# A change to a kernel

A Trainium2 kernel in raw Bass. Each change is traced through the code before it is run; then its result is given, and at the end why.

## The inputs

The reference program's inputs, by name, type and shape:

~~~text
x: float32 [4, 512, 256]
ctx_1024: float32 [4, 512, 256]
g_xattn: float32 [1]
g_ffn: float32 [1]
L0_xattn_Wq: float32 [256, 256]
L0_xattn_bq: float32 [256]
L0_xattn_Wk: float32 [256, 256]
L0_xattn_bk: float32 [256]
L0_xattn_Wv: float32 [256, 256]
L0_xattn_bv: float32 [256]
L0_xattn_Wf: float32 [16, 64]
L0_xattn_bf: float32 [64]
L0_xattn_Wo: float32 [256, 256]
L0_xattn_bo: float32 [256]
L0_ffn_index_b: int32 [512]
L0_ffn_index_t: int32 [512]
L0_ffn_sw1: float32 [128, 256]
L0_ffn_sb1: float32 [128]
L0_ffn_sw2: float32 [128, 256]
L0_ffn_sb2: float32 [128]
L0_ffn_sw3: float32 [256, 128]
L0_ffn_sb3: float32 [256]
L0_ffn_s_ln_g: float32 [128]
L0_ffn_s_ln_b: float32 [128]
L0_ffn_sg_w: float32 [1, 256]
L0_ffn_sg_b: float32 [1]
L0_ffn_eg_w: float32 [8, 256]
L0_ffn_eg_b: float32 [8]
L0_ffn_exp_bias: float32 [8]
L0_ffn_ew1: float32 [8, 128, 256]
L0_ffn_eb1: float32 [8, 128]
L0_ffn_ew2: float32 [8, 128, 256]
L0_ffn_eb2: float32 [8, 128]
L0_ffn_ew3: float32 [8, 256, 128]
L0_ffn_eb3: float32 [8, 256]
L0_ffn_sel_ln_g: float32 [128]
L0_ffn_sel_ln_b: float32 [128]
~~~

## The kernel

This version passes the check below. Parts that the changes do not touch are left out, as marked.

~~~python
from contextlib import ExitStack
import concourse.bass as bass
from concourse import mybir
P = 128
F32 = mybir.dt.float32
F32R = mybir.dt.float32r
BF16 = mybir.dt.bfloat16
I32 = mybir.dt.int32
U32 = mybir.dt.uint32
ALU = mybir.AluOpType
ACT = mybir.ActivationFunctionType
AX_X = mybir.AxisListType.X
LN_EPS = 1e-5
ATT_EPS = 1e-8
def flamingo_block(nc, x, ctx_t, w_q, w_k, w_v, w_o, w_f_diag, rows_a, rows_b, cols, sw12, sw3, w_gate, ew, eb, index,
                   ident, out):
    NB, S, D = 4, 512, x.shape[1]
    N = NB * S
    T = S // P
    KD = D // P
    HD, FD = 16, w_f_diag.shape[1] // 2
    PAIRS = D // (2 * HD)
    PG = PAIRS // KD
    H = sw3.shape[0]
    E = w_gate.shape[1] - 1
    EP = E // 2
    MT = index.shape[2]
    M = MT * P
    EC = ew.shape[1]
    ECB = EC // NB
    assert 2 * FD == P and H == P and PG == 4 and T == 4 and MT == 4 and KD == 2 and ECB * NB == EC
# ... lines 32 to 37 stand in the diff
        return a.rearrange("(g p) d -> p g d", p=P)
    def by_k(a):
        return a.rearrange("(k p) n -> p k n", p=P)
    with ExitStack() as ctx:
        def sb(name, shape, dt=F32):
            return ctx.enter_context(nc.sbuf_tensor(name, shape, dt))
        def sb_split(name, shape):
            return sb(name + "_hi", shape, F32R), sb(name + "_lo", shape, F32R)
        def sem(name):
            return ctx.enter_context(nc.semaphore(name))
# ... lines 48 to 51 left out
        ew2 = sb_split("ews", [P, EC, 512])
        rows_sb = sb("rows_sb", [P, rows_a.shape[1]])
        rows2_sb = sb("rows2_sb", [P, rows_b.shape[1]])
        cols_sb = sb("cols_sb", [P, cols.shape[1]])
# ... lines 56 to 64 left out
        eb3p = sb("eb3p", [3 * E, 512], BF16)
        eb_st = sb("eb_st", [3 * E, 512])
        neg_half = sb("neg_half", [P, 16])
        att_eps = sb("att_eps", [P, 1])
        tanh_g = sb("tanh_g", [P, 2])
        table = sb("table", [P, 1])
        tbo = sb("tbo", [P, D])
        xs = sb("xs", [P, NB * T, D])
        x1 = xs
        ctx_sb = sb("ctx_sb", [P, KD, S])
# ... lines 75 to 78 left out
        nm_cur = sb("nm_cur", [P, T])
        rs_cur = sb("rs_cur", [P, T])
        xn = sb("xn", [P, T, D])
        xnT2 = sb_split("xnT", [P, KD, S])
# ... lines 83 to 94 left out
        aT2 = ctx2
        ew_st = sb("ew_st", [P, ECB, 512])
# ... lines 97 to 103 left out
        sg, hu, hz, zn = (kf[:, 0, 512 * 0:512 * 1], kf[:, 0, 512:1024], kf[:, 1, 0:512], kf[:, 1, 512:1024])
        sg, hu, hz, zn = (a.rearrange("p (t h) -> p t h", t=T) for a in (sg, hu, hz, zn))
        sh2 = (kf[:, 2, :].rearrange("p (t d) -> p t d", t=T), kTf[:].rearrange("p k (n d) -> p (k n) d", d=D))
        yo2 = (kf[:, 3, :].rearrange("p (t d) -> p t d", t=T), qTf[:].rearrange("p k (n d) -> p (k n) d", d=D))
# ... lines 108 to 129 stand in the diff
        sidx = sb("sidx", [P, MT], U32)
        stg = sb("stg", [P, MT, 6])
        mvg = sb("mvg", [P, MT, 2])
        veg = sb("veg", [P, MT])
        nmg = sb("nmg", [P, MT])
        rsg = sb("rsg", [P, MT])
# ... lines 136 to 142 left out
        oh = sb("oh", [P, MT, E])
        oh3 = sb("oh3", [P, MT, 3, E], BF16)
        top = sb("top", [P, MT])
# ... lines 146 to 160 stand in the diff
            return b[:].rearrange("p (t d) -> p t d", t=4)
        in_wk, in_ctx_a, in_ctx_b, in_ctx, in_wv, in_x0, in_x, in_cols, in_rows, in_id, in_wq, in_wf, in_wo, in_ffn, in_moe, in_wg, in_idx, in_ew = (
            sem(n) for n in ("in_wk", "in_ctx_a", "in_ctx_b", "in_ctx", "in_wv", "in_x0", "in_x", "in_cols", "in_rows", "in_id", "in_wq",
                             "in_wf", "in_wo", "in_ffn", "in_moe", "in_wg", "in_idx", "in_ew"))
        x1_stored, xg_in, shg_in, scattered = (sem(n) for n in ("x1_stored", "xg_in", "shg_in", "scattered"))
        sh_stored = (sem("sh_stored_even"), sem("sh_stored_odd"))
        out_stored = (sem("out_stored_even"), sem("out_stored_odd"))
        consts_ready, tanh_ready, tbo_ready, bf_consts, parts, bf3_step = (
# ... lines 169 to 171 left out
        x_cur_in, cur_ready, held, pool_held, act_held = (
            sem(n) for n in ("x_cur_in", "cur_ready", "held", "pool_held", "act_held"))
        (w_hi, w_lo, ctx0_hi, ctx_hi, ctx_ready, ew_hi, ew_lo, kT_ready, xnT_hi, xnT_ready, qT_ready,
         aT_hi, aT_ready) = (
            sem(n) for n in ("w_hi", "w_lo", "ctx0_hi", "ctx_hi", "ctx_ready", "ew_hi", "ew_lo", "kT_ready",
                             "xnT_hi", "xnT_ready", "qT_ready", "aT_hi", "aT_ready"))
        pe_k, pe_v, pe_xt, pe_q, pe_kf, pe_qf, pe_kv, pe_kvt, pe_den, pe_num, pe_wo = (
            sem(n) for n in ("pe_k", "pe_v", "pe_xt", "pe_q", "pe_kf", "pe_qf", "pe_kv", "pe_kvt", "pe_den", "pe_num", "pe_wo"))
        (xn_ready, xb_ready, v_ready, kf_act, kf_dve, qf_act, qf_dve, kvs_ready, kvd_zero, kvd_ready,
         num_ready, den_ready, rden_ready, at_ready, x1_ready) = (
            sem(n) for n in ("xn_ready", "xb_ready", "v_ready", "kf_act", "kf_dve",
# ... lines 183 to 188 stand in the diff
         zn_ready, z_hi, zT_ready, sh_ready, yo_ready) = (
            sem(n) for n in ("sg_ready", "hu_ready", "hz_ready", "st3_ready",
                             "mv3_ready", "ve3_ready", "rs3_ready", "zn_ready", "z_hi", "zT_ready", "sh_ready",
                             "yo_ready"))
        idx_step, idx_ready, dve_g, rsg_ready, xgn_ready, pe_xgt, xgT_hi, xgT_ready, pe_gate, gate_added, sc_ready = (
            sem(n) for n in ("idx_step", "idx_ready", "dve_g", "rsg_ready", "xgn_ready", "pe_xgt", "xgT_hi", "xgT_ready",
                             "pe_gate", "gate_added", "sc_ready"))
        rank_ready, route_step, dif_ready, swt_ready, oh_ready, oh3_ready, pe_oht, ohT_ready, pe_eb, ebs_ready = (
# ... lines 197 to 209 stand in the diff
        def row2(a, n):
            return rows2_sb[:, a:a + n]
        def col(a):
# ... lines 213 to 218 stand in the diff
            a = stage[:, n, :]
            return a.rearrange("p (k n) -> p k n", k=like.shape[1]) if len(like.shape) == 3 else a[:, 0:like.shape[1]]
# ... lines 221 to 278 left out
        def _(pe):
            def mm3(dst, lhs, rhs, start, stop):
                pe.matmul(dst, lhs[0], rhs[0], start=start, stop=False)
                pe.matmul(dst, lhs[1], rhs[0], start=False, stop=False)
                return pe.matmul(dst, lhs[0], rhs[1], start=False, stop=stop)
            def cut(pair, *at):
                return tuple(a[at] for a in pair)
# ... lines 286 to 412 left out
            def bias(dst, at_):
                pe.matmul(dst, ones3[:], bias3[:, at_:at_ + 256], start=True, stop=False)
            def ffn_up(b, n):
                for t in (2 * n, 2 * n + 1):
                    dst = halves(bank[6 + n])[:, t % 2, :]
# ... lines 418 to 421 left out
            def up_again(b):
# ... lines 423 to 426 left out
                for n in range(2):
                    pe.wait_ge(hz_ready, 2 * b - 1 + n)
                    ffn_up(b, n)
            def z_t(b):
                if b:
                    pe.wait_ge(z_hi, b)
                pe.wait_ge(zn_ready, 4 * b + 4)
# ... lines 434 to 448 stand in the diff
            pe.wait_ge(w_lo, W_SW3)
            pe.wait_ge(bf_consts, 3)
            pe.wait_ge(parts, 5)
# ... lines 452 to 477 left out
            def expert_up(t, j):
                if t and j < 2:
                    pe.wait_ge(h_pick, 4 * (t - 1) + 2 * j + 2)
                elif t:
                    pe.wait_ge(h_part, 4 * (t - 1) + 2 * j - 2)
                for k in range(KD):
                    last = mm3(bank[j][:], cut(xgT2, ALL, k, tok(t)), cut(ew2, ALL, k * EP + j), k == 0, k == KD - 1)
                last.then_inc(pe_hm, 1)
# ... lines 486 to 492 stand in the diff
                    pe.wait_ge(zm_hi, t)
                else:
# ... lines 495 to 548 stand in the diff
                st, w, s_, v = SPLITS[n]
                act.wait_ge(s_, v)
                act.activation(w[0][:], st, ACT.Copy).then_inc(w_hi, 1)
            def split_evac(dst, m, src, hi_sem, b=None):
                kw = {} if b is None else {"bias": b}
# ... lines 554 to 638 left out
            def rows_hi(n):
                for k in range(KD):
                    act.wait_ge(pe_xt, 2 * n + 1 + k)
                    act.activation(ffn_rows2[n - NB][0][:, k, :], bank[k][:], ACT.Copy).then_inc(xnT_hi, 1)
            def gate_sigmoid(b, n, first=False):
                act.wait_ge(pe_h, 2 * b + 1 + n)
# ... lines 645 to 660 stand in the diff
            num_copies(NB - 1)
            gate_sigmoid(0, 1, True)
            output_hi(NB - 1, 0, 2 * NB)
# ... lines 664 to 679 stand in the diff
                act.activation(full[:, k, :], bank[k][:], ACT.Copy).then_inc(xg_full, 1)
            for k in range(KD):
                act.activation(xgT2[0][:, k, :], bank[k][:], ACT.Copy).then_inc(xgT_hi, 1)
# ... lines 683 to 738 stand in the diff
                return dve.tensor_tensor(dst, whole, hi.bitcast(F32), ALU.subtract).then_inc(done, 1)
            def stats(src, st, mv, n, st_sem, mv_sem, total, by_register):
                for t in range(n):
                    last = dve.bn_stats(st[:, t, :], src(t))
                last.then_inc(st_sem, 1)
                aggregate(st, mv, n, st_sem, mv_sem, total, total, by_register)
            def aggregate(st, mv, n, st_sem, mv_sem, st_total, mv_total, by_register):
# ... lines 746 to 766 left out
            def link(sem_, ins):
                step[0] += 1
                ins.then_inc(sem_, 1)
                dve.wait_ge(sem_, step[0])
# ... lines 771 to 838 left out
            def attention(b, first):
# ... lines 840 to 878 left out
                src = bank[0][:].rearrange("p (n g d) -> p (n g) d", n=2 * KD, g=PG)
                dst = kvd[:].rearrange("p n g d -> p (n g) d")
                for a in range(2):
                    dve.tensor_copy(dst[64 * a:64 * a + 64, :, HD * a:HD * a + HD],
                                    src[64 * a:64 * a + 64, :, HD * a:HD * a + HD]).then_inc(kvd_ready, 1)
                if b == 0:
# ... lines 885 to 930 stand in the diff
            output_lo(NB - 1)
# ... lines 932 to 943 stand in the diff
            swiglu_stats(2)
            step[0] = 0
            dve.wait_ge(xg_in, 16 * MT)
            for t in range(MT):
                last = dve.bn_stats(stg[:, t, :], xg[:, t, :])
            link(dve_g, last)
# ... lines 950 to 962 stand in the diff
                dve.wait_ge(xg_full, k + 1)
# ... lines 964 to 966 left out
            dve.tensor_tensor(lg[:], bank[5][:, 0:MT * (E + 1)].rearrange("p (t e) -> p t e", t=MT),
                              bc(row2(R_GB, E + 1), MT), ALU.add).then_inc(gate_added, 1)
# ... lines 969 to 977 left out
            dve.tensor_tensor(oh[:], eq[:], bcl(m2[:], E), ALU.is_equal).then_inc(oh_ready, 1)
            dve.wait_ge(oh_ready, 1)
            for r in range(3):
                last = dve.tensor_copy(oh3[:, :, r, :], oh[:])
            last.then_inc(oh3_ready, 1)
# ... lines 983 to 1049 stand in the diff
            def norm_prepare(n):
                if n < NB:
                    pool.wait_ge(mv1_ready, n + 1)
                    mv = mv1[:, n * T:n * T + T, :]
                else:
                    pool.wait_ge(mv2_ready, n - NB + 1)
                    mv = mv2[:, (n - NB) * T:(n - NB) * T + T, :]
# ... lines 1057 to 1090 left out
            def attention(b, first):
# ... lines 1092 to 1104 left out
                rows = bass.ds(b * T, T)
# ... lines 1106 to 1114 left out
                if b == 1:
                    pool.wait_ge(in_id, 16)
                    pool.tensor_copy(ident_bf[:], ident_sb[:]).then_inc(bf_consts, 1)
                    pool.tensor_copy(ones3[:], pm_sb[:, 0:1].to_broadcast([P, P])).then_inc(bf_consts, 1)
                    pool.wait_ge(in_moe, 64)
                    bias_parts(row2(R_SB, 2 * H + D), bias3[:], part_st[:], pm_sb[:, 1:2], pm_sb[:, 2:3], 0)
                elif b == 2:
                    bias_parts(eb_st[:], eb3p[:], part_st[0:3 * E, :], pm_sb[0:3 * E, 3:4], pm_sb[0:3 * E, 4:5], 5)
# ... lines 1123 to 1130 stand in the diff
            def rows_low(n):
                for m in range(KD):
# ... lines 1133 to 1147 left out
            rs3_pow(0)
            z_low(0)
            pool.wait_ge(x1_stored, 16 * NB)
            pool.wait_ge(idx_ready, 1)
# ... lines 1152 to 1184 stand in the diff
                    pool.wait_ge(shg_in, 16 * MT)
                pool.tensor_scalar(base[:, t, :], shg[:, t, :], cw[:, 1, t:t + 1], 0.0, ALU.mult, ALU.add)\
                    .then_inc(base_step, 1)
                pool.wait_ge(base_step, t + 1)
                pool.tensor_tensor(base[:, t, :], base[:, t, :], xg[:, t, :], ALU.add).then_inc(base_ready, 1)
            def scatter(t):
# ... lines 1191 to 1194 left out
                pool.indirect_dma_start(out, bass.IndirectOffsetOnAxis(ap=sidx[:, t:t + 1], axis=0), fin[:, t, :], None,
                                        bounds_check=N - 1, oob_is_err=False).then_inc(scattered, 16)
            def gather_shared(t):
# ... lines 1198 to 1230 stand in the diff
def kernel(**inputs):
    import numpy as np
# ... lines 1233 to 1236 left out
    NB, S, D = a["x"].shape
    HD, FD = a["Wf"].shape
    E, H = a["eb1"].shape
    M = a["index_b"].shape[0]
# ... lines 1241 to 1243 left out
    rows_a = np.concatenate([a["bv"], a["bf"], a["bo"], a["g_xattn"], a["g_ffn"]])[None, :]
    rows_b = np.concatenate([a["sb1"], a["sb2"], a["sb3"], a["eg_b"], a["sg_b"], a["exp_bias"]])[None, :]
    part = np.arange(P)
    part_mask = np.stack([part < 3, -1 * (part >= 1), -1 * (part >= 2), -1 * (part >= E), -1 * (part >= 2 * E),
# ... lines 1248 to 1254 stand in the diff
    arrays = {
        "x": a["x"].reshape(NB * S, D),
        "ctx_t": a["ctx_1024"].reshape(NB * S, D).T,
# ... lines 1258 to 1274 left out
~~~

## The check

Each version is built for the chip and then run in the instruction-level simulator with its race detector on. The run must end, and the outputs must be finite and agree with the reference within bounds. A version can fail by a data race, a semaphore race, a deadlock, NaN or inf, wrong values, a read of memory that it has not written, or a refusal by the build. The simulator fills memory that was never written with NaN and refuses most reads of bytes that still belong to an earlier tile.

## Change 1, to the kernel above

~~~diff
--- before.py
+++ after.py
@@ -32,6 +32,7 @@
     R_BV, R_BF, R_BO, R_GX = 0, D, D + FD, 2 * D + FD
     R_SB, R_GB, R_XB = 0, 2 * H + D, 2 * H + D + E + 1
     C_BQ, C_BK, C_BF, C_SG, C_SB, C_EG, C_EB, C_PM, C_ROW_BF = 0, 2, 4, 5, 6, 7, 8, 9, 17
+    C_PAIR = C_ROW_BF + FD
     scratch_x1 = nc.dram_tensor("scratch_x1", (N, D), F32).ap()
     scratch_sh = nc.dram_tensor("scratch_sh", (N, D), F32).ap()
     def by_tile(a):
@@ -108,22 +109,28 @@
         z_full = (kf_sum[:, 0:S], kf_sum[:, S:2 * S])
         zT2 = tuple(tuple(a[:, n, :] for a in aT2) for n in range(2))
         st3 = sb("st3", [P, T, 6])
-        mv3 = sb("mv3", [P, T, 2])
+        mv3 = sb("mv3", [P, NB * T, 2])
         ve3 = sb("ve3", [P, T])
         nm3 = sb("nm3", [P, T])
         rs3 = sb("rs3", [P, T])
+        nr3 = sb("nr3", [P, T])
+        nr_cur = sb("nr_cur", [P, T])
+        nrg = sb("nrg", [P, MT])
         xg, shg = (qf[:, 2 * n:2 * n + 2, :].rearrange("p a n -> p (a n)").rearrange("p (t d) -> p t d", t=MT)
                    for n in range(2))
         ebs = qf[:, 4:8, :]
         xgn, base, fin = xs[:, 0:4, :], xs[:, 4:8, :], xs[:, 8:12, :]
-        acc_h, acc_y = xs[:, 12:16, :], ctx_sb[:].rearrange("p k (n d) -> p (k n) d", d=D)
+        acc_h = xgn
         part_h = (x_cur[:], at[:].rearrange("p k (n d) -> p (k n) d", d=D))
-        part_y = (xn[:], ew_st[:, 0:2, :].rearrange("p k (n d) -> p (k n) d", d=D))
+        mask = ew_st[:].rearrange("p c n -> p (c n)").bitcast(BF16)[:, 0:EP * M].rearrange("p (j m) -> p j m", j=EP)
         ffn_rows2 = (xnT2, kT2, xnT2, kT2)
         xgT2 = kT2
         sgm, hum, hzm, znm = (vv[:, n, :].rearrange("p (i h) -> p i h", i=2) for n in range(4))
         zfm = kf_sum[:, S:S + 2 * P].rearrange("p (i q) -> p i q", i=2)
-        zTm2 = tuple(a[:, 1, :].rearrange("p (i q) -> p i q", q=P) for a in aT2)
+        zhm, zlm = (a[:, 0, 0:2 * P].rearrange("p (i q) -> p i q", q=P) for a in xnT2)
+        zTm2 = tuple(a[:].rearrange("p i (j q) -> p i j q", q=P) for a in aT2)
+        pair_bf = eb_st[:, 256:512].bitcast(BF16).rearrange("p (j q) -> p j q", j=EP)
+        par = sb("par", [P, MT, 2])
         idx_i = sb("idx_i", [P, 2, MT], I32)
         idf = sb("idf", [P, 8, MT])
         gidx = sb("gidx", [P, MT], U32)
@@ -146,15 +153,14 @@
         dif = sb("dif", [P, MT])
         swt = sb("swt", [P, 2, MT])
         cw = sb("cw", [P, 2, MT])
-        ohT = sb("ohT", [3 * E, MT, P], BF16)
+        ohT = eb_st[:, 0:256].bitcast(BF16).rearrange("p (t q) -> p t q", t=MT)
         stm = sb("stm", [P, MT, 6])
         mvm = sb("mvm", [P, MT, 2])
         vem = sb("vem", [P, MT])
-        nmm = sb("nmm", [P, MT])
+        nrm = sb("nrm", [P, MT])
         rsm = sb("rsm", [P, MT])
         bank = [ctx.enter_context(nc.psum_tensor(f"bank{i}", [P, 512], F32)) for i in range(8)]
-        down_bank = [bank[n] for n in (5, 6, 7, 5, 6, 7, 5, 6, 0, 1, 2, 3, 5, 6, 7, 0)]
-        down_before = [max((v for v in range(u) if down_bank[v] is down_bank[u]), default=None) for u in range(16)]
+        down_bank = (bank[6], bank[7])
         def halves(b):
             return b[:].rearrange("p (t d) -> p t d", t=2)
         def quarters(b):
@@ -183,6 +189,9 @@
                              "qf_act", "qf_dve", "kvs_ready", "kvd_zero", "kvd_ready", "num_ready", "den_ready", "rden_ready", "at_ready",
                              "x1_ready"))
         st2_ready, mv2_ready = (sem(n) for n in ("st2_ready", "mv2_ready"))
+        pair_ready, par_ready, pe_mask, mask_ready, rs3_step, g_step, last_ready, m_step, zlm_ready, y_done, mvm_ready = (
+            sem(n) for n in ("pair_ready", "par_ready", "pe_mask", "mask_ready", "rs3_step", "g_step", "last_ready", "m_step",
+                             "zlm_ready", "y_done", "mvm_ready"))
         pe_h, pe_zt, pe_y, rows_lo_ready = (sem(n) for n in ("pe_h", "pe_zt", "pe_y", "rows_lo_ready"))
         last_xn_ready = sem("last_xn_ready")
         (sg_ready, hu_ready, hz_ready, st3_ready, mv3_ready, ve3_ready, rs3_ready,
@@ -197,13 +206,12 @@
             sem(n) for n in ("rank_ready", "route_step", "dif_ready", "swt_ready", "oh_ready", "oh3_ready", "pe_oht",
                              "ohT_ready", "pe_eb", "ebs_ready"))
         cw_ready, base_step = sem("cw_ready"), sem("base_step")
-        (h_pick, h_two, h_half, y_pick, y_two, y_half, f_step) = (
-            sem(n) for n in ("h_pick", "h_two", "h_half", "y_pick", "y_two", "y_half", "f_step"))
-        h_sum, y_sum, xg_full = sem("h_sum"), sem("y_sum"), sem("xg_full")
+        h_pick, h_two, h_half, h_sum, xg_full, y_step = (
+            sem(n) for n in ("h_pick", "h_two", "h_half", "h_sum", "xg_full", "y_step"))
         (pe_hm, h_part, hs_ready, sgm_ready, dve_m, ve_m_ready, rsm_ready, znm_ready, pe_ztm, zm_hi, zTm_ready,
-         pe_ym, y_part, base_ready, fin_ready) = (
+         pe_ym, base_ready, fin_ready) = (
             sem(n) for n in ("pe_hm", "h_part", "hs_ready", "sgm_ready", "dve_m", "ve_m_ready", "rsm_ready", "znm_ready",
-                             "pe_ztm", "zm_hi", "zTm_ready", "pe_ym", "y_part", "base_ready", "fin_ready"))
+                             "pe_ztm", "zm_hi", "zTm_ready", "pe_ym", "base_ready", "fin_ready"))
         block = ctx.enter_context(nc.Block())
         def row(a, n):
             return rows_sb[:, a:a + n]
@@ -213,6 +221,8 @@
             return cols_sb[:, a:a + 1]
         def bc(a, n):
             return a.unsqueeze(1).to_broadcast([P, n, a.shape[1]])
+        def bc4(a):
+            return a.unsqueeze(1).to_broadcast([P, EP, P])
         def bcl(a, n):
             return a.unsqueeze(2).to_broadcast([P, a.shape[1], n])
         def staged(n, like):
@@ -434,15 +444,15 @@
                 for t in range(T):
                     last = pe.transpose(bank[4][:, t * P:(t + 1) * P], zn[:, t, :], ident_sb[:])
                 last.then_inc(pe_zt, 1)
-            def ffn_down(b, pairs=(0, 1)):
+            def ffn_down(b, first_bank=2):
                 pe.wait_ge(zT_ready, b + 1)
                 pe.wait_ge(x1_ready, 2 * NB)
-                for n in pairs:
+                for n in range(2):
                     if b:
                         pe.wait_ge(sh_ready, 2 * b - 1 + n)
                         pe.wait_ge(yo_ready, 2 * b - 1 + n)
                     for t in (2 * n, 2 * n + 1):
-                        dst = halves(bank[2 + n])[:, t % 2, :]
+                        dst = halves(bank[first_bank + n])[:, t % 2, :]
                         bias(dst, R_SB + 2 * H)
                         last = mm3(dst, cut(zT2[b % 2], ALL, tok(t)), cut(sw3_2, ALL), False, True)
                     last.then_inc(pe_y, 1)
@@ -486,7 +496,16 @@
             def expert_bias(t):
                 if t:
                     pe.wait_ge(ebs_ready, t)
-                pe.matmul(bank[7][:], ohT[:, t, :], eb3p[:], start=True, stop=True).then_inc(pe_eb, 1)
+                pe.matmul(bank[5][:], ohT[:, t, :], eb3p[:], start=True, stop=True).then_inc(pe_eb, 1)
+            def expert_mask(j):
+                if j == 0:
+                    pe.wait_ge(pair_ready, 1)
+                if j < 2:
+                    pe.wait_ge(yo_ready, 2 * NB - 1 + j)
+                else:
+                    pe.wait_ge(mask_ready, j - 1)
+                pe.matmul(bank[6 + j % 2][:], pair_bf[:, j, :], eb_st[:, 0:256].bitcast(BF16), start=True, stop=True)\
+                    .then_inc(pe_mask, 1)
             def z_expert_t(t):
                 pe.wait_ge(znm_ready, t + 1)
                 if t:
@@ -495,54 +514,57 @@
                     pe.wait_ge(z_hi, NB)
                 pe.transpose(bank[4][:, 0:P], znm[:, t % 2, :], ident_sb[:]).then_inc(pe_ztm, 1)
             def expert_down(t):
-                pe.wait_ge(zTm_ready, t + 1)
+                pe.wait_ge(zTm_ready, 2 * t + 2)
+                if t < 2:
+                    pe.wait_ge(mask_ready, 3 + t)
+                else:
+                    pe.wait_ge(y_done, t - 1)
                 for j in range(EP):
-                    u = EP * t + j
-                    if down_before[u] is not None:
-                        before, jb = down_before[u] // EP, down_before[u] % EP
-                        if jb < 2:
-                            pe.wait_ge(y_pick, 4 * before + 2 * jb + 2)
-                        else:
-                            pe.wait_ge(y_part, 4 * before + 2 * jb - 2)
-                    elif t and j == 0:
-                        pe.wait_ge(h_pick, 4 * MT)
-                        pe.wait_ge(h_part, 4 * MT)
-                    mm3(down_bank[u][:], cut(zTm2, ALL, t % 2), cut(ew2, ALL, KD * EP + j), True, True)\
-                        .then_inc(pe_ym, 1)
-                    if j == 1 and t + 1 < MT:
-                        z_expert_t(t + 1)
+                    last = mm3(down_bank[t % 2][:], cut(zTm2, ALL, t % 2, j), cut(ew2, ALL, KD * EP + j), j == 0, j == EP - 1)
+                last.then_inc(pe_ym, 1)
             pe.wait_ge(xgT_ready, KD)
             pe.wait_ge(ew_lo, EC)
-            for j in range(2):
+            for j in range(EP):
+                if j >= 2:
+                    pe.wait_ge(yo_ready, 2 + j - 1)
                 expert_up(0, j)
-            ffn_down(2)
+            pe.wait_ge(hz_ready, 2 * NB)
+            ffn_down(2, 6)
             z_t(NB - 1)
+            pe.wait_ge(gate_added, 1)
             pe.wait_ge(oh3_ready, 1)
-            pe.wait_ge(hz_ready, 2 * NB)
-            bank7_bf = bank[7][:].bitcast(BF16)
+            bank5_bf = bank[5][:].bitcast(BF16)
             for t in range(MT):
-                last = pe.transpose(bank7_bf[0:3 * E, t * P:(t + 1) * P], oh3[:, t, :, :].rearrange("p r e -> p (r e)"),
+                last = pe.transpose(bank5_bf[0:3 * E, t * P:(t + 1) * P], oh3[:, t, :, :].rearrange("p r e -> p (r e)"),
                                     ident_bf[:])
             last.then_inc(pe_oht, 1)
-            ffn_down(NB - 1)
+            expert_up(1, 0)
             pe.wait_ge(parts, 10)
             pe.wait_ge(ohT_ready, 1)
             expert_bias(0)
-            for j in range(2, EP):
-                pe.wait_ge(yo_ready, 2 * NB - 1 + j - 2)
-                expert_up(0, j)
-                expert_bias(j - 1)
-            expert_up(1, 0)
-            expert_bias(MT - 1)
-            for j in range(1, EP):
-                expert_up(1, j)
-            pe.wait_ge(ebs_ready, MT)
+            expert_up(1, 1)
+            ffn_down(NB - 1, 6)
+            expert_bias(1)
+            expert_up(1, 2)
+            expert_bias(2)
+            expert_up(1, 3)
+            expert_bias(3)
+            for j in range(2):
+                expert_mask(j)
             z_expert_t(0)
-            for t in range(MT):
-                if t + 2 < MT:
-                    for j in range(EP):
-                        expert_up(t + 2, j)
-                expert_down(t)
+            for j in range(EP):
+                expert_up(2, j)
+                if j < 2:
+                    expert_mask(2 + j)
+            expert_down(0)
+            z_expert_t(1)
+            for j in range(EP):
+                expert_up(3, j)
+            expert_down(1)
+            z_expert_t(2)
+            expert_down(2)
+            z_expert_t(3)
+            expert_down(3)
         @block.scalar
         def _(act):
             def weight_hi(n):
@@ -645,16 +667,36 @@
                 if not first:
                     act.wait_ge(hz_ready, 2 * b)
                 act.activation(sg[:, 2 * n:2 * n + 2, :], halves(bank[6 + n])[:, :, 0:H], ACT.Sigmoid).then_inc(sg_ready, 1)
+            def z_norm(b):
+                act.wait_ge(rs3_ready, b + 1)
+                if b:
+                    act.wait_ge(pe_zt, b)
+                for t in range(T):
+                    act.activation(zn[:, t, :], hz[:, t, :], ACT.Identity, bias=nr3[:, t:t + 1], scale=rs3[:, t:t + 1])\
+                       .then_inc(zn_ready, 1)
+            def last_rows():
+                act.wait_ge(last_ready, 1)
+                act.wait_ge(pe_xt, 4 * NB - 2)
+                for t in range(T):
+                    act.activation(xn[:, t, :], x1[:, (NB - 1) * T + t, :], ACT.Identity, bias=nr_cur[:, t:t + 1],
+                                   scale=rs_cur[:, t:t + 1]).then_inc(last_xn_ready, 1)
+            def gathered_norm():
+                act.wait_ge(rsg_ready, 1)
+                act.wait_ge(yo_ready, 2)
+                for t in range(MT):
+                    last = act.activation(xgn[:, t, :], xg[:, t, :], ACT.Identity, bias=nrg[:, t:t + 1], scale=rsg[:, t:t + 1])
+                last.then_inc(xgn_ready, 1)
             def z_evac(b):
                 act.wait_ge(pe_zt, b + 1)
                 act.activation(z_full[b % 2], bank[4][:], ACT.Identity, bias=col(C_SB), scale=col(C_SG))
                 act.activation(zT2[b % 2][0], bank[4][:], ACT.Identity, bias=col(C_SB), scale=col(C_SG)).then_inc(z_hi, 1)
-            def shared_evac(b, pairs=(0, 1)):
-                for n in pairs:
+            def shared_evac(b, first_bank=2):
+                for n in range(2):
                     act.wait_ge(pe_y, 2 * b + 1 + n)
                     if b >= 2:
                         act.wait_ge(sh_stored[b % 2], 16)
-                    act.activation(sh2[b % 2][:, 2 * n:2 * n + 2, :], halves(bank[2 + n]), ACT.Copy).then_inc(sh_ready, 1)
+                    act.activation(sh2[b % 2][:, 2 * n:2 * n + 2, :], halves(bank[first_bank + n]), ACT.Copy)\
+                       .then_inc(sh_ready, 1)
             act.wait_ge(tanh_ready, 1)
             gate_sigmoid(0, 0, True)
             den_copies(NB - 1)
@@ -664,16 +706,21 @@
             rows_evac(NB + 1, xnT_ready, 2 * NB + 1, dst=kT2)
             output_hi(NB - 1, 1, 2 * NB)
             rows_evac(NB + 2, xnT_ready, 2 * NB + 3)
+            z_norm(0)
             gate_sigmoid(1, 0)
             gate_sigmoid(1, 1)
             z_evac(0)
             gate_sigmoid(2, 0)
             gate_sigmoid(2, 1)
             shared_evac(0)
+            last_rows()
+            z_norm(1)
             rows_hi(NB + 3)
             z_evac(1)
             gate_sigmoid(3, 0)
             gate_sigmoid(3, 1)
+            z_norm(2)
+            gathered_norm()
             shared_evac(1)
             for k in range(KD):
                 act.wait_ge(pe_xgt, k + 1)
@@ -683,56 +730,68 @@
             z_evac(2)
             act.wait_ge(gate_added, 1)
             act.activation(sc[:], lg[:], ACT.Sigmoid).then_inc(sc_ready, 1)
-            shared_evac(2)
+            z_norm(NB - 1)
+            act.wait_ge(parts, 10)
+            act.activation(pair_bf, cols_sb[0:3 * E, C_PAIR:C_PAIR + EP].unsqueeze(2).to_broadcast([3 * E, EP, P]), ACT.Copy)\
+               .then_inc(pair_ready, 1)
+            shared_evac(2, 6)
             z_evac(NB - 1)
             act.wait_ge(pe_oht, 1)
-            act.activation(ohT[:], bank[7][:].bitcast(BF16)[0:3 * E, 0:MT * P].rearrange("p (t q) -> p t q", t=MT),
+            act.activation(ohT, bank[5][:].bitcast(BF16)[0:3 * E, 0:MT * P].rearrange("p (t q) -> p t q", t=MT),
                            ACT.Copy).then_inc(ohT_ready, 1)
             act.wait_ge(dif_ready, 1)
             act.activation(swt[:, 0, :], dif[:], ACT.Sigmoid).then_inc(swt_ready, 1)
             act.activation(swt[:, 1, :], dif[:], ACT.Sigmoid, scale=-1.0).then_inc(swt_ready, 1)
-            shared_evac(NB - 1)
-            def pick(t, banks, made, dst, free, done):
+            def pick_hidden(t):
                 if t >= 2:
-                    act.wait_ge(free, t - 1)
+                    act.wait_ge(hs_ready, t - 1)
                 for j in range(2):
-                    act.wait_ge(made, EP * t + j + 1)
-                    for par in range(2):
-                        act.activation(dst[t % 2][:, 2 * j + par, :], halves(banks(j))[:, par, :], ACT.Copy,
-                                       scale=oh[:, t, 2 * j + par:2 * j + par + 1]).then_inc(done, 1)
-            def pick_hidden(t):
-                pick(t, lambda j: bank[j], pe_hm, part_h, hs_ready, h_pick)
-            def pick_down(t):
-                pick(t, lambda j: down_bank[EP * t + j], pe_ym, part_y, fin_ready, y_pick)
+                    act.wait_ge(pe_hm, EP * t + j + 1)
+                    for r in range(2):
+                        act.activation(part_h[t % 2][:, 2 * j + r, :], halves(bank[j])[:, r, :], ACT.Copy,
+                                       scale=oh[:, t, 2 * j + r:2 * j + r + 1]).then_inc(h_pick, 1)
             def expert_bias(t):
                 act.wait_ge(pe_eb, t + 1)
-                act.activation(ebs[:, t, :], bank[7][:], ACT.Copy).then_inc(ebs_ready, 1)
+                act.activation(ebs[:, t, :], bank[5][:], ACT.Copy).then_inc(ebs_ready, 1)
+            def expert_mask(j):
+                act.wait_ge(pe_mask, j + 1)
+                act.activation(mask[:, j, :], bank[6 + j % 2][:], ACT.Copy).then_inc(mask_ready, 1)
             def expert_gate(t):
                 act.wait_ge(hs_ready, t + 1)
                 act.activation(sgm[:, t % 2, :], acc_h[:, 2 * (t % 2), 0:H], ACT.Sigmoid).then_inc(sgm_ready, 1)
+            def expert_norm(t):
+                act.wait_ge(rsm_ready, t + 1)
+                if t >= 2:
+                    act.wait_ge(pe_ztm, t - 1)
+                act.activation(znm[:, t % 2, :], hzm[:, t % 2, :], ACT.Identity, bias=nrm[:, t:t + 1], scale=rsm[:, t:t + 1])\
+                   .then_inc(znm_ready, 1)
             def expert_z(t):
                 act.wait_ge(pe_ztm, t + 1)
                 if t >= 2:
-                    act.wait_ge(zTm_ready, t - 1)
-                    act.wait_ge(pe_ym, EP * (t - 1))
-                act.activation(zfm[:, t % 2, :], bank[4][:, 0:P], ACT.Identity, bias=col(C_EB), scale=col(C_EG))
-                act.activation(zTm2[0][:, t % 2, :], bank[4][:, 0:P], ACT.Identity, bias=col(C_EB), scale=col(C_EG))\
+                    act.wait_ge(zTm_ready, 2 * (t - 1))
+                act.activation(zhm[:, t % 2, :], bank[4][:, 0:P], ACT.Identity, bias=col(C_EB), scale=col(C_EG))
+                act.activation(zfm[:, t % 2, :], bank[4][:, 0:P], ACT.Identity, bias=col(C_EB), scale=col(C_EG))\
                    .then_inc(zm_hi, 1)
-            expert_bias(0)
             act.wait_ge(oh_ready, 1)
             pick_hidden(0)
+            expert_bias(0)
+            shared_evac(NB - 1, 6)
             for t in range(1, MT):
                 expert_bias(t)
             expert_gate(0)
             pick_hidden(1)
+            for j in range(2):
+                expert_mask(j)
+            expert_norm(0)
+            for j in range(2, EP):
+                expert_mask(j)
             expert_z(0)
             for t in range(1, MT):
                 expert_gate(t)
                 if t + 1 < MT:
                     pick_hidden(t + 1)
-                pick_down(t - 1)
+                expert_norm(t)
                 expert_z(t)
-            pick_down(MT - 1)
         @block.vector
         def _(dve):
             def low(dst, whole, hi, done):
@@ -885,46 +944,32 @@
                     x_stats(3)
             for b in range(NB):
                 attention(b, b == 0)
-            def swiglu(b, ns=(0, 1)):
-                for n in ns:
+            def swiglu(b):
+                for n in range(2):
                     two = slice(2 * n, 2 * n + 2)
                     dve.wait_ge(sg_ready, 2 * b + 1 + n)
                     dve.tensor_tensor(hu[:, two, :], halves(bank[6 + n])[:, :, 0:H], sg[:, two, :], ALU.mult)\
                        .then_inc(hu_ready, 1)
                     dve.wait_ge(hu_ready, 2 * b + 1 + n)
+                    if b:
+                        dve.wait_ge(zn_ready, 4 * b)
                     dve.tensor_tensor(hz[:, two, :], halves(bank[6 + n])[:, :, H:2 * H], hu[:, two, :], ALU.mult)\
                        .then_inc(hz_ready, 1)
             def swiglu_stats(b):
                 dve.wait_ge(hz_ready, 2 * b + 2)
                 dve.sem_inc(held, 1)
-                stats(lambda t: hz[:, t, :], st3, mv3, T, st3_ready, mv3_ready, b + 1, True)
-                dve.tensor_scalar(ve3[:], mv3[:, :, 1], LN_EPS, None, ALU.add).then_inc(ve3_ready, 1)
-                dve.tensor_scalar(nm3[:], mv3[:, :, 0], -1.0, None, ALU.mult).then_inc(ve3_ready, 1)
-            def swiglu_norm(b, first):
-                dve.wait_ge(rs3_ready, b + 1)
-                dve.wait_ge(ve3_ready, 2 * b + 2)
-                if not first:
-                    dve.wait_ge(pe_zt, b)
-                for t in range(T):
-                    dve.tensor_scalar(zn[:, t, :], hz[:, t, :], nm3[:, t:t + 1], rs3[:, t:t + 1], ALU.add, ALU.mult)\
-                       .then_inc(zn_ready, 1)
-            def last_rows():
-                dve.wait_ge(cur_ready, 4 * NB)
-                dve.wait_ge(pe_xt, 4 * NB - 2)
-                for t in range(T):
-                    dve.tensor_scalar(xn[:, t, :], x1[:, (NB - 1) * T + t, :], nm_cur[:, t:t + 1], rs_cur[:, t:t + 1],
-                                      ALU.add, ALU.mult).then_inc(last_xn_ready, 1)
+                stats(lambda t: hz[:, t, :], st3, mv3[:, b * T:b * T + T, :], T, st3_ready, mv3_ready, b + 1, True)
             def rows_lo(n):
                 for k in range(KD):
                     dve.wait_ge(xnT_hi, 2 * n + 1 + k)
                     rows2 = ffn_rows2[n - NB]
                     low(rows2[1][:, k, :], bank[k][:], rows2[0][:, k, :], rows_lo_ready)
-            def shared_out(b, pairs=(0, 1)):
-                for n in pairs:
+            def shared_out(b, first_bank=2):
+                for n in range(2):
                     dve.wait_ge(sh_ready, 2 * b + 1 + n)
                     if b >= 2:
                         dve.wait_ge(out_stored[b % 2], 16)
-                    dve.scalar_tensor_tensor(yo2[b % 2][:, 2 * n:2 * n + 2, :], halves(bank[2 + n]), tanh_g[:, 1:2],
+                    dve.scalar_tensor_tensor(yo2[b % 2][:, 2 * n:2 * n + 2, :], halves(bank[first_bank + n]), tanh_g[:, 1:2],
                                              x1[:, bass.ds(b * T + 2 * n, 2), :], ALU.mult, ALU.add).then_inc(yo_ready, 1)
             for c in range(KD):
                 normalise(NB - 1, c)
@@ -932,12 +977,9 @@
             swiglu(0)
             swiglu_stats(0)
             residual(NB - 1, (bank[2], bank[3]))
-            swiglu_norm(0, True)
             swiglu(1)
             x1_stats(NB - 1)
             swiglu_stats(1)
-            last_rows()
-            swiglu_norm(1, False)
             rows_lo(NB + 3)
             swiglu(2)
             shared_out(0)
@@ -950,13 +992,6 @@
             for t in range(MT):
                 last = dve.bn_aggr(mvg[:, t, :], stg[:, t, :])
             link(dve_g, last)
-            link(dve_g, dve.tensor_scalar(veg[:], mvg[:, :, 1], LN_EPS, None, ALU.add))
-            link(dve_g, dve.tensor_scalar(nmg[:], mvg[:, :, 0], -1.0, None, ALU.mult))
-            swiglu_norm(2, False)
-            dve.wait_ge(rsg_ready, 1)
-            for t in range(MT):
-                last = dve.tensor_scalar(xgn[:, t, :], xg[:, t, :], nmg[:, t:t + 1], rsg[:, t:t + 1], ALU.add, ALU.mult)
-            last.then_inc(xgn_ready, 1)
             swiglu(3)
             shared_out(1)
             for k in range(KD):
@@ -983,67 +1018,88 @@
             link(route_step, dve.tensor_tensor(sx[:], sc[:, :, 0:E], oh[:], ALU.mult))
             link(route_step, dve.reduce_sum(top[:], sx[:], AX_X))
             dve.tensor_tensor(dif[:], top[:], sc[:, :, E], ALU.subtract).then_inc(dif_ready, 1)
-            swiglu_norm(NB - 1, False)
-            shared_out(NB - 2)
-            shared_out(NB - 1)
+            dve.reduce_sum(par[:], oh[:].rearrange("p t (j r) -> p t r j", r=2), AX_X).then_inc(par_ready, 1)
+            shared_out(NB - 2, 6)
             dve.wait_ge(swt_ready, 2)
             dve.tensor_scalar(cw[:], swt[:], tanh_g[:, 1:2], None, ALU.mult).then_inc(cw_ready, 1)
-            def select(t, banks, made, start, acc, done, rest, rest_half, total_sem):
+            def select_hidden(t):
+                acc = acc_h
                 for j in (2, 3):
-                    dve.wait_ge(made, EP * t + j + 1)
-                    for par in range(2):
-                        src, slot = halves(banks(j))[:, par, :], acc[:, 2 * (t % 2) + par, :]
-                        w = oh[:, t, 2 * j + par:2 * j + par + 1]
+                    dve.wait_ge(pe_hm, EP * t + j + 1)
+                    for r in range(2):
+                        src, slot = halves(bank[j])[:, r, :], acc[:, 2 * (t % 2) + r, :]
+                        w = oh[:, t, 2 * j + r:2 * j + r + 1]
                         if j == 3:
-                            dve.wait_ge(done, 4 * t + par + 1)
+                            dve.wait_ge(h_part, 4 * t + r + 1)
                             ins = dve.scalar_tensor_tensor(slot, src, w, slot, ALU.mult, ALU.add)
-                        elif par:
+                        elif r:
                             ins = dve.tensor_scalar(slot, src, w, None, ALU.mult)
                         else:
-                            ins = dve.scalar_tensor_tensor(slot, src, w, start, ALU.mult, ALU.add)
-                        ins.then_inc(done, 1)
-                dve.wait_ge(done, 4 * t + 4)
+                            dve.wait_ge(ebs_ready, t + 1)
+                            ins = dve.scalar_tensor_tensor(slot, src, w, ebs[:, t, 0:2 * H], ALU.mult, ALU.add)
+                        ins.then_inc(h_part, 1)
+                dve.wait_ge(h_part, 4 * t + 4)
                 even, odd = acc[:, 2 * (t % 2), :], acc[:, 2 * (t % 2) + 1, :]
-                dve.tensor_tensor(odd, even, odd, ALU.add).then_inc(total_sem, 1)
-                dve.wait_ge(total_sem, t + 1)
-                dve.wait_ge(rest_half, t + 1)
-                return dve.tensor_tensor(even, odd, rest[t % 2][:, 0, :], ALU.add)
+                dve.tensor_tensor(odd, even, odd, ALU.add).then_inc(h_sum, 1)
+                dve.wait_ge(h_sum, t + 1)
+                dve.wait_ge(h_half, t + 1)
+                return dve.tensor_tensor(even, odd, part_h[t % 2][:, 0, :], ALU.add)
             step[0] = 0
             def expert_hidden(t):
+                select_hidden(t).then_inc(hs_ready, 1)
+            def expert_swiglu(t):
                 i, even = t % 2, acc_h[:, 2 * (t % 2), :]
-                dve.wait_ge(ebs_ready, t + 1)
-                select(t, lambda j: bank[j], pe_hm, ebs[:, t, 0:2 * H], acc_h, h_part, part_h, h_half, h_sum)\
-                    .then_inc(hs_ready, 1)
                 dve.wait_ge(hs_ready, t + 1)
                 dve.wait_ge(sgm_ready, t + 1)
                 link(dve_m, dve.tensor_tensor(hum[:, i, :], even[:, 0:H], sgm[:, i, :], ALU.mult))
+                if t >= 2:
+                    dve.wait_ge(znm_ready, t - 1)
                 link(dve_m, dve.tensor_tensor(hzm[:, i, :], even[:, H:2 * H], hum[:, i, :], ALU.mult))
                 link(dve_m, dve.bn_stats(stm[:, t, :], hzm[:, i, :]))
-                link(dve_m, dve.bn_aggr(mvm[:, t, :], stm[:, t, :]))
-                dve.tensor_scalar(vem[:, t:t + 1], mvm[:, t, 1:2], LN_EPS, None, ALU.add).then_inc(ve_m_ready, 1)
-                link(dve_m, dve.tensor_scalar(nmm[:, t:t + 1], mvm[:, t, 0:1], -1.0, None, ALU.mult))
-            def expert_norm(t):
+                dve.bn_aggr(mvm[:, t, :], stm[:, t, :]).then_inc(mvm_ready, 1)
+            def expert_masked(t):
                 i = t % 2
-                dve.wait_ge(rsm_ready, t + 1)
+                if t == 0:
+                    dve.wait_ge(mask_ready, EP)
+                dve.wait_ge(pe_y, 2 * (NB - 2) + 2 * i + 2)
                 if t >= 2:
-                    dve.wait_ge(pe_ztm, t - 1)
-                dve.tensor_scalar(znm[:, i, :], hzm[:, i, :], nmm[:, t:t + 1], rsm[:, t:t + 1], ALU.add, ALU.mult)\
-                   .then_inc(znm_ready, 1)
+                    dve.wait_ge(pe_ym, t - 1)
+                m = mask[:, :, t * P:(t + 1) * P]
+                dve.wait_ge(zm_hi, t + 1)
+                dve.tensor_tensor(zTm2[0][:, i, :, :], bc4(zhm[:, i, :].bitcast(F32)), m, ALU.mult).then_inc(zTm_ready, 1)
+                dve.wait_ge(zlm_ready, t + 1)
+                dve.tensor_tensor(zTm2[1][:, i, :, :], bc4(zlm[:, i, :].bitcast(F32)), m, ALU.mult).then_inc(zTm_ready, 1)
             def combine(t):
-                select(t, lambda j: down_bank[EP * t + j], pe_ym, ebs[:, t, 2 * H:2 * H + D], acc_y, y_part,
-                       part_y, y_half, y_sum).then_inc(f_step, 1)
-                dve.wait_ge(f_step, t + 1)
+                b = down_bank[t % 2]
+                dve.wait_ge(pe_ym, t + 1)
+                dve.wait_ge(par_ready, 1)
+                dve.scalar_tensor_tensor(fin[:, t, :], halves(b)[:, 0, :], par[:, t, 0:1], ebs[:, t, 2 * H:2 * H + D],
+                                         ALU.mult, ALU.add).then_inc(y_step, 1)
+                dve.wait_ge(y_step, 2 * t + 1)
+                dve.scalar_tensor_tensor(fin[:, t, :], halves(b)[:, 1, :], par[:, t, 1:2], fin[:, t, :],
+                                         ALU.mult, ALU.add).then_inc(y_step, 1)
+                dve.wait_ge(y_step, 2 * t + 2)
+                dve.sem_inc(y_done, 1)
                 dve.wait_ge(base_ready, t + 1)
-                dve.scalar_tensor_tensor(fin[:, t, :], acc_y[:, 2 * (t % 2), :], cw[:, 0, t:t + 1], base[:, t, :],
+                dve.scalar_tensor_tensor(fin[:, t, :], fin[:, t, :], cw[:, 0, t:t + 1], base[:, t, :],
                                          ALU.mult, ALU.add).then_inc(fin_ready, 1)
-            for t in range(MT):
-                expert_hidden(t)
-                if t == 2:
-                    combine(0)
-                expert_norm(t)
+            expert_hidden(0)
+            expert_swiglu(0)
+            shared_out(NB - 1, 6)
+            expert_hidden(1)
+            expert_swiglu(1)
+            expert_masked(0)
+            expert_hidden(2)
+            expert_swiglu(2)
+            expert_masked(1)
+            combine(0)
+            expert_hidden(3)
+            expert_swiglu(3)
+            expert_masked(2)
             combine(1)
-            combine(MT - 2)
-            combine(MT - 1)
+            expert_masked(3)
+            combine(2)
+            combine(3)
         @block.gpsimd
         def _(pool):
             pool.dma_start(idx_i[:], index).then_inc(in_idx, 16)
@@ -1123,8 +1179,16 @@
             for b in range(NB):
                 attention(b, b == 0)
             def rs3_pow(b):
+                mv = mv3[:, b * T:b * T + T, :]
+                pool.wait_ge(mv3_ready, b + 1)
+                if b:
+                    pool.wait_ge(zn_ready, 4 * b)
+                pool.tensor_scalar(ve3[:], mv[:, :, 1], LN_EPS, 1.0, ALU.add, ALU.mult).then_inc(ve3_ready, 1)
+                pool.tensor_scalar(nm3[:], mv[:, :, 0], -1.0, 0.0, ALU.mult, ALU.add).then_inc(ve3_ready, 1)
                 pool.wait_ge(ve3_ready, 2 * b + 2)
-                pool.tensor_tensor(rs3[:], ve3[:], neg_half[:, 0:T], ALU.pow).then_inc(rs3_ready, 1)
+                pool.tensor_tensor(rs3[:], ve3[:], neg_half[:, 0:T], ALU.pow).then_inc(rs3_step, 1)
+                pool.wait_ge(rs3_step, b + 1)
+                pool.tensor_tensor(nr3[:], nm3[:], rs3[:], ALU.mult).then_inc(rs3_ready, 1)
             def z_low(b):
                 pool.wait_ge(z_hi, b + 1)
                 pool.tensor_tensor(zT2[b % 2][1], z_full[b % 2], zT2[b % 2][0].bitcast(F32), ALU.subtract).then_inc(zT_ready, 1)
@@ -1152,33 +1216,43 @@
             gather_x1(0)
             gather_x1(1)
             norm_prepare(NB + 3)
+            pool.wait_ge(cur_ready, 4 * NB)
+            pool.tensor_tensor(nr_cur[:], nm_cur[:], rs_cur[:], ALU.mult).then_inc(last_ready, 1)
             rs3_pow(1)
             gather_x1(2)
             gather_x1(3)
             z_low(1)
             rs3_pow(2)
-            pool.wait_ge(dve_g, 3)
-            pool.tensor_tensor(rsg[:], veg[:], neg_half[:, 0:MT], ALU.pow).then_inc(rsg_ready, 1)
+            pool.wait_ge(dve_g, 2)
+            pool.tensor_scalar(veg[:], mvg[:, :, 1], LN_EPS, 1.0, ALU.add, ALU.mult).then_inc(g_step, 1)
+            pool.tensor_scalar(nmg[:], mvg[:, :, 0], -1.0, 0.0, ALU.mult, ALU.add).then_inc(g_step, 1)
+            pool.wait_ge(g_step, 2)
+            pool.tensor_tensor(rsg[:], veg[:], neg_half[:, 0:MT], ALU.pow).then_inc(g_step, 1)
+            pool.wait_ge(g_step, 3)
+            pool.tensor_tensor(nrg[:], nmg[:], rsg[:], ALU.mult).then_inc(rsg_ready, 1)
+            rs3_pow(3)
             z_low(2)
-            rs3_pow(3)
             z_low(3)
             def expert_scale(t):
+                pool.wait_ge(mvm_ready, t + 1)
+                pool.tensor_scalar(vem[:, t:t + 1], mvm[:, t, 1:2], LN_EPS, 1.0, ALU.add, ALU.mult).then_inc(ve_m_ready, 1)
                 pool.wait_ge(ve_m_ready, t + 1)
-                pool.tensor_tensor(rsm[:, t:t + 1], vem[:, t:t + 1], neg_half[:, 0:1], ALU.pow).then_inc(rsm_ready, 1)
+                pool.tensor_tensor(rsm[:, t:t + 1], vem[:, t:t + 1], neg_half[:, 0:1], ALU.pow).then_inc(m_step, 1)
+                pool.wait_ge(m_step, t + 1)
+                pool.tensor_scalar(nrm[:, t:t + 1], mvm[:, t, 0:1], -1.0, rsm[:, t:t + 1], ALU.mult, ALU.mult)\
+                    .then_inc(rsm_ready, 1)
             def z_expert_low(t):
                 pool.wait_ge(zm_hi, t + 1)
-                pool.tensor_tensor(zTm2[1][:, t % 2, :], zfm[:, t % 2, :], zTm2[0][:, t % 2, :].bitcast(F32),
-                                   ALU.subtract).then_inc(zTm_ready, 1)
-            def half(t, part, picked, two, done):
-                rows = part[t % 2]
-                pool.wait_ge(picked, 4 * t + 4)
-                pool.tensor_tensor(rows[:, 0:2, :], rows[:, 0:2, :], rows[:, 2:4, :], ALU.add).then_inc(two, 1)
-                pool.wait_ge(two, t + 1)
-                pool.tensor_tensor(rows[:, 0, :], rows[:, 0, :], rows[:, 1, :], ALU.add).then_inc(done, 1)
+                if t >= 2:
+                    pool.wait_ge(zTm_ready, 2 * (t - 1))
+                pool.tensor_tensor(zlm[:, t % 2, :], zfm[:, t % 2, :], zhm[:, t % 2, :].bitcast(F32),
+                                   ALU.subtract).then_inc(zlm_ready, 1)
             def half_hidden(t):
-                half(t, part_h, h_pick, h_two, h_half)
-            def half_down(t):
-                half(t, part_y, y_pick, y_two, y_half)
+                rows = part_h[t % 2]
+                pool.wait_ge(h_pick, 4 * t + 4)
+                pool.tensor_tensor(rows[:, 0:2, :], rows[:, 0:2, :], rows[:, 2:4, :], ALU.add).then_inc(h_two, 1)
+                pool.wait_ge(h_two, t + 1)
+                pool.tensor_tensor(rows[:, 0, :], rows[:, 0, :], rows[:, 1, :], ALU.add).then_inc(h_half, 1)
             def base_rows(t):
                 if t == 0:
                     pool.wait_ge(cw_ready, 1)
@@ -1198,33 +1272,29 @@
                 pool.indirect_dma_start(shg[:, t, :], None, scratch_sh, bass.IndirectOffsetOnAxis(ap=gidx[:, t:t + 1], axis=0))\
                     .then_inc(shg_in, 16)
             half_hidden(0)
+            expert_scale(0)
+            half_hidden(1)
+            expert_scale(1)
+            z_expert_low(0)
             pool.wait_ge(sh_stored[0], 32)
             pool.wait_ge(sh_stored[1], 32)
             gather_shared(0)
             gather_shared(1)
-            expert_scale(0)
-            half_hidden(1)
-            z_expert_low(0)
+            half_hidden(2)
             gather_shared(2)
             gather_shared(3)
-            expert_scale(1)
-            half_hidden(2)
+            z_expert_low(1)
+            expert_scale(2)
             base_rows(0)
-            z_expert_low(1)
-            half_down(0)
-            expert_scale(2)
             half_hidden(3)
-            base_rows(1)
             scatter(0)
             z_expert_low(2)
+            expert_scale(3)
+            base_rows(1)
             base_rows(2)
-            expert_scale(3)
-            half_down(1)
             z_expert_low(3)
-            half_down(2)
             base_rows(3)
             scatter(1)
-            half_down(3)
             scatter(2)
             scatter(3)
             pool.wait_ge(scattered, 16 * MT)
@@ -1248,7 +1318,8 @@
                           part % 32 < 3, -1 * (part % 32 >= 1), -1 * (part % 32 >= 2)], axis=1).astype(f32)
     cols = np.stack([a["bq"][:P], a["bq"][P:], a["bk"][:P], a["bk"][P:], np.tile(a["bf"], 2), a["s_ln_g"],
                      a["s_ln_b"], a["sel_ln_g"], a["sel_ln_b"]], axis=1)
-    cols = np.concatenate([cols, part_mask, np.tile(a["bf"], (P, 1))], axis=1)
+    pair_mask = (part[:, None] < E) & (part[:, None] // 2 == np.arange(E // 2)[None, :])
+    cols = np.concatenate([cols, part_mask, np.tile(a["bf"], (P, 1)), pair_mask.astype(f32)], axis=1)
     up = np.concatenate([a["ew1"], a["ew2"]], axis=1).transpose(2, 0, 1).reshape(2, P, E // 2, 4 * H)
     up = up.transpose(1, 0, 2, 3).reshape(P, E, 4 * H)
     down = a["ew3"].transpose(2, 0, 1).reshape(P, E // 2, 2 * D)
~~~

### Trace

1. The diff, hunk by hunk.
- `C_PAIR`: a new column index into `cols_sb`.
- Buffers: `mv3` is widened; `nr3`, `nr_cur`, `nrg`, `par`, `nrm` are new. `acc_h` moves to `xgn`. `mask` lies over `ew_st`, `zhm`/`zlm` over `xnT2`, `zTm2` over all of `aT2`, and `pair_bf` and `ohT` over `eb_st`. The down banks become 6 and 7.
- Semaphores: 12 new names, 6 removed.
- PE: `ffn_down` gets a bank argument, `expert_mask` is added, `expert_down` accumulates over pairs, and the tail is reordered.
- ACT: takes `z_norm`, `last_rows`, `gathered_norm`, `expert_norm`, the mask copies and `pair_bf`.
- DVE: loses the norms and `select` for the down part; gains `par`, `expert_masked` and a short `combine`.
- Pool: computes variance, scale and bias products; `half_down` goes.
- Host: `pair_mask` columns.

2. Shapes. `expert_up` waits and `oh` columns give EP = 4, E = 8, D = 256, EC = 12, ECB = 3. `mask` needs EP*M = 2048 bf16 of the 3072 in `ew_st`. `ohT` is 256 fp32 words as 512 bf16, viewed (4, 128); `pair_bf` has the same size. `C_PAIR` = 17 + 64 = 81, and the host places 9 + 8 + 64 columns before `pair_mask`. `zTm2` splits 512 into 4 x 128. New SBUF is under 300 bytes per partition against 1024 freed by `ohT`, so space shrinks.

3. Arithmetic. `pair_bf[:, j, q]` is 1 for partitions 2j and 2j+1 below E, so the mask matmul gives, on every partition, 1 where token m chose pair j. Partitions 8 to 23 hold zero weights. Masked z times `ew2[KD*EP + j]`, summed over j with `j == 0` starting and `j == EP - 1` stopping, leaves even-expert and odd-expert results in the two halves of the bank. `par[:, t, r]` sums `oh` over j at parity r and selects the half. The bias enters once, from `ebs[:, t, 2 * H:2 * H + D]`. Norms become x*rs + (-mean*rs), equal to the old form. Multiplying an already rounded high part by 0 or 1 stays exact.

4. Operands. Each new DVE op takes at most one PSUM tensor, as the Trainium skill's PSUM page demands; `combine` reads one half and SBUF `ebs` or `fin`. Pool touches only SBUF. The mask matmul writes one full fp32 bank, 512 columns. The mask reaches SBUF through ACT. All legal.

5. Is `eb_st` still needed when ACT overwrites it? `act.wait_ge(parts, 10)` precedes `pair_bf` and also `ohT`. The body of `bias_parts` is left out; its starts 0 and 5 agree with a total of 10. PE reads `ohT` after `ohT_ready`, and `pair_bf` after `pair_ready`.

6. Is `ew_st` free for `mask`? PE waits `ew_lo` EC before any expert matmul, and ACT writes the mask only after `pe_mask`. The chain closes it. DVE waits `mask_ready` EP before reading.

7. Does `gathered_norm` overwrite x1 rows still in use? It waits `rsg_ready`, which comes after `xg_in`, and `yo_ready` 2, the end of `shared_out(0)`, the reader of rows 0:4. The later `acc_h` writes follow `pe_hm`, and PE waited `xgT_ready`, so the transposes have read `xgn`. `base` follows `cw_ready`, after `shared_out(1)`. `fin` follows `pe_ym`, which PE raises only after `ffn_down(3, 6)` has waited `yo_ready` 6, the end of `shared_out(2)`.

8. Banks 6 and 7. `ffn_down(2, 6)` follows `hz_ready` 8, so SwiGLU is done there. `ffn_down(3, 6)` waits `sh_ready` and `yo_ready` 5 and 6. Mask 0 and 1 wait `yo_ready` 7 and 8; 2 and 3 wait `mask_ready` 1 and 2. `expert_down(0)` waits `mask_ready` 3, the last copy from bank 6, and (1) waits 4. Down 2 and 3 wait `y_done` 1 and 2, raised after `y_step` 2 and 4 are met. No collision.

9. Banks 2, 3, 4, 5. `expert_up(0, 2)` and `(0, 3)` wait `yo_ready` 3 and 4, the last readers of banks 2 and 3. Bank 5: `gate_added` before the one-hot transposes, `ohT_ready` before bias 0, `ebs_ready` t afterwards. Bank 4: `z_hi` NB, then `zm_hi` t, raised by the second of ACT's two reads.

10. `zTm2` lies over live `zT2`. Slot 0 waits `pe_y` 2*2+0+2 = 6, the end of `ffn_down(2)`; slot 1 waits 8. For t = 2, `pe_ym` 1 frees slot 0. `zhm` at t = 2 waits `zTm_ready` 2, both products of t = 0; Pool waits the same for `zlm`. `zfm[0]` was read before `zlm_ready` 1, which DVE had to meet before `zTm_ready` 2. `zfm` over `z_full[1]` follows `pe_ztm` 1, itself after `zT_ready` 4.

11. Reused norm buffers. Could `hz` be overwritten early? `swiglu` waits `zn_ready` 4b first. `ve3`, `rs3`, `nr3` also wait 4b. `zn` waits `pe_zt` b. `hzm` waits `znm_ready` t-1, `znm` waits `pe_ztm` t-1. The pow and product steps wait `rs3_step`, `g_step` 2 and 3, and `m_step`. `last_rows` follows `last_ready` and `pe_xt` 14.

12. Can the new ACT order deadlock in the middle? `z_norm(0)` needs only `mv3_ready` 1, before `swiglu(1)`. `z_norm(1)` needs `zn_ready` 4 and `mv3_ready` 2 through Pool, plus `pe_zt` 1; `swiglu(2)` waits for it while `gate_sigmoid(2)` is already past. `z_norm(2)` sits after `gate_sigmoid(3)`, so PE must issue up-projection 3 before z transpose 2; `last_rows` sits after `shared_evac(0)`, so PE must issue `ffn_down(0)` before the last row transposes. Those PE lines are left out. ACT's own evacuation order (`shared_evac(0)`, `rows_hi(NB + 3)`, `z_evac(1)`, `gate_sigmoid(3)`, later `z_evac(2)`) matches that order but does not prove it.

13. The tail, t = 0. ACT: `ohT`, `swt`, pick 0, bias 0, `shared_evac(3)`. PE: up(1,0) needs `h_pick` 2, bias 0, up(1,1) needs 4, `ffn_down(3)` raises `pe_y` 8. Bias 2 needs `ebs_ready` 2, which ACT gives after `shared_evac(3)`. Up(1,2) needs `h_part` 2, from DVE `expert_hidden(0)`, which waits `ebs_ready` 1. Mask 0 needs `yo_ready` 7, so DVE must finish `expert_swiglu(0)`, needing `sgm_ready` 1, after bias 3 on ACT; PE issues bias 3 before mask 0. No cycle.

14. Middle and end. PE issues mask 2 after up(2,0) (`h_pick` 6, pick 1 is before the mask copies on ACT) and mask 3 after up(2,1). Pool `expert_scale(1)` before `z_expert_low(0)` needs `mvm_ready` 2; DVE runs `expert_swiglu(1)` before `expert_masked(0)`, and `expert_gate(1)` follows `expert_z(0)`, which needs only `pe_ztm` 1. `combine(0)` needs `base_ready` 1; Pool reaches it after `expert_scale(2)`, fed by `expert_swiglu(2)` earlier on DVE. `combine(1)` needs `base_ready` 2 after `expert_scale(3)`, fed by `expert_swiglu(3)`. `scatter(0)` precedes `z_expert_low(2)`, and `combine(0)` precedes `expert_masked(2)`. `expert_down(3)` needs `y_done` 2 and `combine(1)` stands before `expert_masked(3)`. The queues drain.

15. Weighing. No fault was found in printed lines. The riskiest new access is `expert_masked` writing `zTm2` over the shared FFN's `zT2`; `dve.wait_ge(pe_y, 2 * (NB - 2) + 2 * i + 2)` closes it. The residual risk is the unseen PE order against ACT's moved norms, then a detail of unseen helpers. The forecast is that the version passes.

Verdict before the run: it passes the check (chance of passing: 83 in 100).

### Result

The version passed the check. It also gave the right result on a Trainium2 chip.

## Why change 1 passed

A near version failed with a data race:

~~~text
RaceCondition: Single-core race (core 0)
WRITE(xs) without proper synchronization with prior op READ(xs) which is DVE instruction #268, but this WRITE is only synchronized with DVE instructions through #265.
Prior Instruction I-2093 : DVE TensorScalarPtr wait:S[out_stored_odd]>=16 out=[dt.float32@qTf_set+512:[[1024, 128], [1, 512]]] in=[dt.float32@bank7_set:[[512, 128], [1, 512]], dt.float32@tanh_g_set+1:[[2, 128], [1, 1]], dt.float32@xs_set+3584:[[4096, 128], [1, 512]]] op0=AluOpType.mult reverse0=False op1=AluOpType.add reverse1=False apply_transpose=False is_tensor_scalar_addr=False is_scalar_tensor_tensor=True is_tensor_tensor_scan=False negate_second_output=False  update:S[yo_ready]++1
[cut]
~~~

From that version to this one:

~~~diff
--- before.py
+++ after.py
@@ -121,5 +121,5 @@
         ebs = qf[:, 4:8, :]
         xgn, base, fin = xs[:, 0:4, :], xs[:, 4:8, :], xs[:, 8:12, :]
-        acc_h = xs[:, 12:16, :]
+        acc_h = xgn
         part_h = (x_cur[:], at[:].rearrange("p k (n d) -> p (k n) d", d=D))
         mask = ew_st[:].rearrange("p c n -> p (c n)").bitcast(BF16)[:, 0:EP * M].rearrange("p (j m) -> p j m", j=EP)
~~~

The place most easily broken is `acc_h`, because `expert_hidden(0)` now runs before `shared_out(NB - 1, 6)`. The line `acc_h = xgn` puts the accumulator in `xs` rows 0 to 3. Those rows are dead by then: `gathered_norm` waits `yo_ready` 2 before filling them, and the first accumulator write waits `pe_hm` 3. PE raised that only after `xgT_ready`, so the transposes of `xgn` have been read.

The near version used rows 12 to 15, which hold the last batch of x1. The prior read named in the message starts at `xs_set+3584`. 3584 / 256 = 14, so it is the second read of `shared_out(NB - 1, 6)`, rows 14 and 15. The message cuts off the writer. It is likely the first accumulator write of `expert_hidden(1)`, which goes to row 14 after waits on `pe_hm` and `ebs_ready` but none on `yo_ready`. PE's waits for `yo_ready` 7 and 8 come only in `expert_mask`, after `expert_up(1, 2)`.

By the code, `expert_hidden(0)` would also have overwritten rows 12 and 13 before `shared_out` read them as x1; no run shows that.

The deciding rule is the message's: a DVE write must be synchronised with an earlier DVE instruction's read of the same bytes, even though both are on one engine.

The trace in hindsight. The forecast was right. Step 7 decided it. It closed the new place of `acc_h` with `yo_ready` 2, `pe_hm` and `xgT_ready`. Step 15 named `zTm2` as the riskiest access, a different place from the one the near version broke. That line holds too, with `pe_y` 6 and 8. Step 12 rested on left-out PE lines for the order of the up-projections, z transposes and last row transposes, and step 5 on the unseen body of `bias_parts`. The passing check settles both doubts for the simulator, and the chip gave the right result.

To carry over. When an accumulator moves onto a shared buffer and the consumer calls are reordered, check that every earlier reader of exactly those rows has signalled through a semaphore the first new write depends on. Include readers on the same Vector queue.
